# A change to a kernel

A Trainium2 kernel in raw Bass. Each change is traced through the code before it is run; then its result is given, and at the end why.

## The inputs

From the reference program:

~~~python
kernel_name = 'mk_audio_tower_d1_tok_aud1d768_r4_af593a'
~~~

The reference program's inputs, by name, type and shape:

~~~text
x: float32 [4, 120000]
L0_tok_cw0: float32 [128, 1, 10]
L0_tok_cb0: float32 [128]
L0_tok_gw0: float32 [128]
L0_tok_gb0: float32 [128]
L0_tok_cw1: float32 [128, 128, 3]
L0_tok_cb1: float32 [128]
L0_tok_gw1: float32 [128]
L0_tok_gb1: float32 [128]
L0_tok_cw2: float32 [128, 128, 3]
L0_tok_cb2: float32 [128]
L0_tok_gw2: float32 [128]
L0_tok_gb2: float32 [128]
L0_tok_cw3: float32 [128, 128, 3]
L0_tok_cb3: float32 [128]
L0_tok_gw3: float32 [128]
L0_tok_gb3: float32 [128]
L0_tok_cw4: float32 [128, 128, 3]
L0_tok_cb4: float32 [128]
L0_tok_gw4: float32 [128]
L0_tok_gb4: float32 [128]
L0_tok_cw5: float32 [128, 128, 2]
L0_tok_cb5: float32 [128]
L0_tok_gw5: float32 [128]
L0_tok_gb5: float32 [128]
L0_tok_pw: float32 [192, 128]
L0_tok_pb: float32 [192]
L0_attn_W_Q: float32 [12, 192, 64]
L0_attn_b_Q: float32 [12, 64]
L0_attn_W_K: float32 [12, 192, 64]
L0_attn_b_K: float32 [12, 64]
L0_attn_W_V: float32 [12, 192, 64]
L0_attn_b_V: float32 [12, 64]
L0_attn_W_O: float32 [12, 64, 192]
L0_attn_b_O: float32 [192]
L0_ffn_gate_w: float32 [192, 8]
L0_ffn_gate_b: float32 [8]
L0_ffn_w1: float32 [8, 192, 768]
L0_ffn_b1: float32 [8, 768]
L0_ffn_w2: float32 [8, 768, 192]
L0_ffn_b2: float32 [8, 192]
~~~

## The kernel

This version passes the check below. Parts that the changes do not touch are left out, as marked.

~~~python
from contextlib import ExitStack
import numpy as np
import concourse.bass as bass
from concourse import mybir
BATCH, SAMPLES = 4, 120000
COLS, PITCH = 125, 126
ROWS = [192, 96, 48, 24, 12, 6]
CONV_LAYERS, CH, GROUP = 6, 128, 4
TAPS0, STRIDE0 = 10, 5
PER_COL = SAMPLES // COLS
SUB, NBLK = 6, 32
WIN = STRIDE0 * (SUB - 1) + TAPS0
WSCALE = 64.0
BLK_STEP = SUB * STRIDE0
D, HEADS, DH, EXPERTS, FF = 192, 12, 64, 8, 768
D1 = D - 128
PAIRS = HEADS // 2
TOK = ROWS[5] * COLS
SEQ = TOK - 1
TT = -(-TOK // 128)
LASTM = TOK - 128 * (TT - 1)
TILES = BATCH * TT
SLOT_TILES = (BATCH * SEQ + EXPERTS * 127) // 128
ROW = 2 * D + 1
NO_TOKEN = 1 << 20
EPS = 1e-5
SCALE = DH ** -0.5
MASKED = -8.0e5
ACT_ENGINE, DVE_ENGINE = "act", "dve"
def tile_rows(i):
    return LASTM if i == TT - 1 else 128
def tower_jobs():
    jobs = []
    t = 0
    for j in range(8):
        jobs += [("conv0", (j, i), (ACT_ENGINE,)) for i in range(3)]
        while t < ROWS[1] // 8 and min(16 * t + 16, ROWS[0] - 1) // 24 <= j - 1:
            jobs.append(("conv", (1, 8 * t, (4, 4)), (ACT_ENGINE,)))
            t += 1
    while t < ROWS[1] // 8:
        jobs.append(("conv", (1, 8 * t, (4, 4)), (ACT_ENGINE,)))
        t += 1
    jobs.append(("group", (1,), (DVE_ENGINE,)))
    for layer in range(2, CONV_LAYERS):
        r = 0
        while r < ROWS[layer]:
            cut = (3, 3) if layer == 5 else (4, 4) if ROWS[layer] - r >= 8 else (4,)
            jobs.append(("conv", (layer, r, cut), (ACT_ENGINE,)))
            r += sum(cut)
        jobs.append(("group", (layer,), (DVE_ENGINE,)))
    jobs += [("embed", (0,), (DVE_ENGINE,)), ("embed", (1,), (DVE_ENGINE,))]
    jobs += [("xtr", (0,), (DVE_ENGINE,)), ("xtr", (1,), (ACT_ENGINE,)), ("xtr", (2,), (DVE_ENGINE,))]
    jobs += [("q", (), (ACT_ENGINE,)), ("k", (), (ACT_ENGINE,)), ("v", (), (ACT_ENGINE,))]
    jobs += [("s", (k,), (ACT_ENGINE,)) for k in range(2)]
    return jobs
PROBS = 3
Z_AT = TT * 128
STEPS = 2 * TT
def pair_jobs(last):
    jobs = []
    for k in range(STEPS):
        ahead = k + 2
        if ahead < STEPS:
            jobs.append(("s", (ahead,), (ACT_ENGINE,)))
        elif ahead == STEPS + 1 and not last:
            jobs.append(("s", (STEPS,), (ACT_ENGINE,)))
        if k in (TT - 1, TT) and not last:
            jobs.append(("q" if k == TT - 1 else "k", (), (ACT_ENGINE,)))
        jobs.append(("pt", (k,), (DVE_ENGINE, ACT_ENGINE) if k % TT >= 4 else (DVE_ENGINE,)))
        if k:
            jobs.append(("z", (k - 1,), (ACT_ENGINE,)))
    if not last:
        jobs.append(("s", (STEPS + 1,), (ACT_ENGINE,)))
    jobs.append(("z", (STEPS - 1,), (ACT_ENGINE,)))
    if not last:
        jobs.append(("v", (), (ACT_ENGINE,)))
    jobs.append(("zt", (), (DVE_ENGINE,)))
    return jobs
def samples_jobs():
    return [("xt", (0,), (DVE_ENGINE,)), ("xt", (1,), (DVE_ENGINE,)), ("gram", (), (DVE_ENGINE,)),
            ("taps", (), (DVE_ENGINE,)), ("chan", (), (DVE_ENGINE,)), ("group", (0,), (DVE_ENGINE,))]
def post_jobs():
    jobs = [("wo", (0,), (DVE_ENGINE,)), ("wo", (1,), (DVE_ENGINE,))]
    xt0, xt1, gram, taps, chan, group = samples_jobs()
    jobs += [xt0, xt1, gram, ("tr", (0,), (DVE_ENGINE,)), ("tr", (1,), (ACT_ENGINE,)), taps,
             ("gate", (), (DVE_ENGINE,)), chan, group]
    return jobs
def setup_jobs():
    jobs = [("cwt", (l,), (DVE_ENGINE,)) for l in range(1, CONV_LAYERS)]
    jobs += [("cw0t", (), (ACT_ENGINE,)), ("pwt", (), (ACT_ENGINE,))] + samples_jobs()
    return jobs + [("pad", (), (ACT_ENGINE,))] * (-len(jobs) % 4)
SETUP, TOWER, PAIR, LAST_PAIR, POST, MOE = range(6)
JOBS = {SETUP: setup_jobs(), TOWER: tower_jobs(), PAIR: pair_jobs(False), LAST_PAIR: pair_jobs(True),
        POST: post_jobs()}
def ring_length(phase):
    return sum(job[0] != "z" for job in JOBS[phase])
while (ring_length(TOWER) + ring_length(LAST_PAIR) + ring_length(POST)) % 4:
    JOBS[POST].append(("pad", (), (DVE_ENGINE,)))
assert ring_length(SETUP) % 4 == 0 and ring_length(PAIR) % 4 == 0
PHASES = (SETUP, TOWER, PAIR, LAST_PAIR, POST)
def ring_positions(phase):
    positions, r, of_pt = [], 0, {}
    for kind, args, _ in JOBS[phase]:
        if kind == "z":
            positions.append(of_pt[args])
            continue
        if kind == "pt":
            of_pt[args] = r
        positions.append(r)
        r += 1
    return positions
RING = {f: ring_positions(f) for f in PHASES}
RING0 = {SETUP: 0, TOWER: 0, PAIR: ring_length(TOWER), LAST_PAIR: ring_length(TOWER),
         POST: ring_length(TOWER) + ring_length(LAST_PAIR)}
def slot_of(phase, n):
    return RING0[phase] + RING[phase][n]
def readers(phase, engine):
    return sum(engine in job[2] for job in JOBS[phase])
NORM_CHUNKS = {1: [9] + [8] * 10 + [7], 2: [9] + [8] * 4 + [7], 3: [9, 8, 7], 4: [9, 3], 5: [6]}
SPLITS = [(0, d) for d in range(24)] + [(l, c) for l in range(1, 5) for c in range(len(NORM_CHUNKS[l]))]
STAGES = 4
def low_engine(layer, piece):
    if layer == 0:
        return DVE_ENGINE if piece % 3 == 2 else "pool"
    return "pool" if piece % 2 else DVE_ENGINE
COUNTS = {
    "ps_full": tuple(len(JOBS[f]) for f in PHASES),
    "act_freed": tuple(readers(f, ACT_ENGINE) for f in PHASES),
    "dve_freed": tuple(readers(f, DVE_ENGINE) for f in PHASES),
    "x_loaded": (32, 32, 0, 0, 0),
    "var_ready": (1, CONV_LAYERS, 0, 0, 2),
    "rstd_ready": (1, CONV_LAYERS, 0, 0, 2),
    "x_split": (2, 0, 0, 0, 1),
    "channel_stats": (1, CONV_LAYERS - 1, 0, 0, 1),
    "affine_ready": (1, CONV_LAYERS - 1, 0, 0, 1),
    "norm_done": (0, sum(len(c) for c in NORM_CHUNKS.values()), 0, 0, 0),
    "hi_done": (0, len(SPLITS), 0, 0, 0),
    "lo_dve": (0, sum(low_engine(*u) == DVE_ENGINE for u in SPLITS), 0, 0, 0),
# ... lines 139 to 149 left out
    "head1_stacked": (0, 64, 64, 0, 0),
    "smax_done": (0, 2, STEPS, STEPS - 2, 0),
    "rinv_ready": (0, 0, STEPS, STEPS, 0),
    "h1_ready": (0, 0, 0, 0, 1),
    "scratch_stored": (16, 0, 0, 0, 64),
    "dve_step": (14, 35, STEPS, STEPS - 2, 16),
}
def lows(engine, unit):
    return sum(low_engine(*u) == engine for u in SPLITS[:SPLITS.index(unit) + 1])
def split_unit_of(layer, row):
    if layer == 0:
        return (0, 3 * (row // 24) + 2)
    return (layer, next(c for c in range(len(NORM_CHUNKS[layer])) if row < sum(NORM_CHUNKS[layer][:c + 1])))
def at(sem, phase, k, b=None, pr=None):
    setup, *each = COUNTS[sem]
    tower, pair, last_pair, post = each
    before_last = tower + (PAIRS - 1) * pair
# ... lines 167 to 175 left out
def act_order(phase):
    order, held = [], None
    for n, (kind, args, who) in enumerate(JOBS[phase]):
        if ACT_ENGINE not in who:
            continue
        if kind == "s" and phase in (PAIR, LAST_PAIR):
            if held is not None:
                order.append(held)
            held = n
            continue
        order.append(n)
        if kind == "z" and held is not None:
            order.append(held)
            held = None
    assert held is None
    return order
ACT_ORDER = {f: act_order(f) for f in PHASES}
def freed(phase, engine, n):
    if engine == ACT_ENGINE and phase in (PAIR, LAST_PAIR):
        return ACT_ORDER[phase].index(n) + 1
    return sum(engine in job[2] for job in JOBS[phase][:n + 1])
def norm_chunk_of(layer, row):
    before = sum(len(NORM_CHUNKS[i]) for i in range(1, layer))
    edge = 0
    for n, rows in enumerate(NORM_CHUNKS[layer]):
        edge += rows
        if row < edge:
            return before + n + 1
def job_index(phase, kind, args):
    return next(n for n, job in enumerate(JOBS[phase]) if job[0] == kind and job[1] == args)
def exp_done(phase, k):
    if k < 2 and phase != TOWER:
        return k - 1
    return freed(phase, ACT_ENGINE, job_index(phase, "s", (k,)))
def transposed_before(phase, k):
    if k < 0:
        return job_index(PAIR, "pt", (k + STEPS,)) + 1 - len(JOBS[PAIR])
    return job_index(phase, "pt", (k,)) + 1
def audio_tower(nc, ins, out):
    fp32, fp16, bf16, i32 = mybir.dt.float32, mybir.dt.float16, mybir.dt.bfloat16, mybir.dt.int32
    ALU, ACT, AX = mybir.AluOpType, mybir.ActivationFunctionType, mybir.AxisListType
    h1_dram = nc.dram_tensor("h1_scratch", (TILES, 128, D), fp32, kind="Internal").ap()
    x2_dram = nc.dram_tensor("x2_scratch", (TILES, 128, D), fp32, kind="Internal").ap()
    slot_dram = nc.dram_tensor("slot_scratch", (SLOT_TILES * 128, ROW), fp32, kind="Internal").ap()
    ctx = ExitStack()
    with ctx:
        def sb(name, shape, dt=fp32):
            return ctx.enter_context(nc.sbuf_tensor(name, shape, dt))
        def sem(name):
            return ctx.enter_context(nc.semaphore(name))
# ... lines 226 to 267 left out
        neg_half = sb("neg_half", [128, TT])
        smax = sb("smax", [128, STEPS])
        nmax = sb("nmax", [128, STEPS])
        rsum = sb("rsum", [128, STEPS])
        rinv = sb("rinv", [128, STEPS])
        logits = sb("logits", [128, TT, EXPERTS])
        pick = sb("pick", [128, TT, EXPERTS])
# ... lines 275 to 278 left out
        xt = sb("xt", [3 * WIN, NBLK, PITCH], fp16)
        H0, Y1 = (ROWS[0] + 1) * PITCH, (ROWS[1] + 1) * PITCH
        STAGE = 8 * PITCH
        ARENA = H0 + Y1 + STAGES * STAGE
        arena = sb("arena", [128, ARENA])
        stage = arena[:, H0 + Y1:ARENA].rearrange("p (s n) -> p s n", s=STAGES)
        def rows_at(first, layer):
            return arena[:, first:first + (ROWS[layer] + 1) * PITCH]
        Y2, Y3, Y4, Y5 = Y1, H0 + 49 * PITCH, 30 * PITCH, H0 + 80 * PITCH
        ys = [None, rows_at(H0, 1), rows_at(Y2, 2), rows_at(Y3, 3), rows_at(Y4, 4), rows_at(Y5, 5)]
        hs = []
        for l, first in enumerate((0, 0, H0, 0, H0)):
            both = rows_at(first, l).bitcast(fp16)
            n = (ROWS[l] + 1) * PITCH
            hs.append((both[:, 0:n], both[:, n:2 * n]))
        cursor = [0]
        def take(n):
            a = arena[:, cursor[0]:cursor[0] + n]
            cursor[0] += n
            return a
# ... lines 299 to 329 left out
        before = take(128)
# ... lines 331 to 351 left out
        for _ in range(2):
            xtile.append(take(D))
            rest.append(take(D + 1))
            xe0.append(take(128))
            xe1.append(take(128))
            hid.append(take(FF))
            hidt.append(take(FF).rearrange("p (c t) -> p c t", c=FF // 128))
            out_tile.append(take(D))
        assert cursor[0] <= ARENA - EXPERTS * (FF + PAIRS * D + D), cursor[0]
        ps = ctx.enter_context(nc.psum_tensor("ps", [128, 8 * 512], fp32))
        def slot(n):
            return ps[:, (n % 4) * 1024:(n % 4 + 1) * 1024]
        def bank(n, i):
            return ps[:, (n % 4) * 1024 + 512 * i:(n % 4) * 1024 + 512 * i + 512]
        S = {name: sem(name) for name in COUNTS}
# ... lines 367 to 383 left out
        N_CONSTS = 15
        N_MOE_CONSTS = 12
        block = ctx.enter_context(nc.Block())
        def wait(eng, name, phase, k, b=None, pr=None):
            assert at(name, phase, k, 0, 0) > 0, (name, phase, k)
            eng.wait_ge(S[name], at(name, phase, k, b, pr))
        def first_layer_rows(a, piece):
            j, i = piece // 3, piece % 3
            rows = a[:, 24 * j * PITCH:24 * (j + 1) * PITCH].rearrange("p (k m c) -> p m k c", m=SUB, c=PITCH)
            return rows[:, 2 * i:2 * i + 2, :, :]
        def split_views(layer, piece):
            if layer == 0:
                src = stage[:, piece % STAGES, :].rearrange("p (m k c) -> p m k c", m=2, c=PITCH)
                return src, first_layer_rows(hs[0][0], piece), first_layer_rows(hs[0][1], piece)
            r = sum(NORM_CHUNKS[layer][:piece])
            cut = slice(r * PITCH, (r + NORM_CHUNKS[layer][piece]) * PITCH)
            return ys[layer][:, cut], hs[layer][0][:, cut], hs[layer][1][:, cut]
        n_weight_dmas = 0
        @block.sync
        def _(sp):
            nonlocal n_weight_dmas
            def load(dst, src):
                nonlocal n_weight_dmas
                sp.dma_start(dst, src, allow_slow_non_contiguous=True).then_inc(weights_loaded, 16)
                n_weight_dmas += 1
            def col(a):
                return a.rearrange("(p a) -> p a", a=1)
# ... lines 411 to 424 left out
            for n, name in enumerate("QKV"):
                for hh in range(2):
                    load(bqkv[DH * hh:DH * hh + DH, n, :],
                         ins[f"L0_attn_b_{name}"].rearrange("(a h) m -> h m a", h=2)[hh, :, :])
            def load_pair(pr):
                for n, name in enumerate("QKV"):
                    w = ins[f"L0_attn_W_{name}"].rearrange("(a h) d m -> a d h m", h=2)
                    for buf, rows in ((wqkv0, (0, 128)), (wqkv1[0:D1], (128, D)), (wqkv1[D1:128], (128, D))):
                        if isinstance(pr, int):
                            src = w[pr, rows[0]:rows[1], :, :]
                        else:
                            src = w[bass.ds(pr, 1), rows[0]:rows[1], :, :].rearrange("a d h m -> (a d) h m")
                        sp.dma_start(buf[:, n, :].rearrange("p (h m) -> p h m", h=2), src
                                     ).then_inc(S["w_loaded"], 16)
            def stack_heads(phase, b, pr=None):
                wait(sp, "parts_ready", phase, 1, b, pr)
                for hh in range(2):
                    if hh == 1 and phase == PAIR:
                        wait(sp, "ps_full", phase, job_index(phase, "s", (STEPS - 1,)) + 1, b, pr)
                    rows = slice(DH * hh, DH * hh + DH)
                    for part in range(2):
                        half = slice(DH * part, DH * part + DH)
                        sp.dma_start(q_stack[half, hh, :], q_parts[rows, part, :]
                                     ).then_inc(S[f"head{hh}_stacked"], 16)
                        sp.dma_start(k_stack[half, hh, :, :], k_parts[rows, :, :]
                                     ).then_inc(S[f"head{hh}_stacked"], 16)
            load_pair(0)
            sp.wait_ge(S["w_split"], 1)
# ... lines 453 to 457 left out
            def store_tokens(b):
                wait(sp, "h1_ready", POST, 1, b)
                for src, dst in ((h, h1_dram), (xn, x2_dram)):
                    full = dst[bass.ds(b * TT, TT - 1), :, :].rearrange("t p d -> p t d")
                    sp.dma_start(full, src[:, 0:TT - 1, :]).then_inc(S["scratch_stored"], 16)
                    last = dst[bass.ds(b * TT + TT - 1, 1), 0:LASTM, :].rearrange("t p d -> p t d")
                    sp.dma_start(last, src[0:LASTM, TT - 1:TT, :]).then_inc(S["scratch_stored"], 16)
# ... lines 465 to 478 left out
            def load_experts(some):
                for e in some:
                    sp.dma_start(w1b[0:D1, e, :], ins["L0_ffn_w1"][e, 128:D, :]).then_inc(experts_loaded, 16)
                    sp.dma_start(w2[:, e, :, :], ins["L0_ffn_w2"][e, :, :].rearrange("(c p) d -> p c d", p=128)
                                 ).then_inc(experts_loaded, 16)
# ... lines 484 to 509 left out
            def load_x(i, par, first=False):
                j = i * 2 + par
                if not first:
                    sp.wait_ge(xt_full, j - 1)
                sp.dma_start(xtile[par], slot_dram[bass.ds(j * 128, 128), 0:D]).then_inc(xtile_loaded[par], 16)
            def load_rest(i, par, first=False):
                j = i * 2 + par
                if not first:
                    sp.wait_ge(out_scattered[par], i * 16)
                    sp.wait_ge(scatter_begun[par], i)
                sp.dma_start(rest[par], slot_dram[bass.ds(j * 128, 128), D:ROW]).then_inc(rest_loaded[par], 16)
# ... lines 521 to 541 left out
            def const(ins_, wait_last=True):
                steps[0] += 1
                ins_.then_inc(consts_ready, 1)
                if wait_last:
                    pool.wait_ge(consts_ready, steps[0])
# ... lines 547 to 566 left out
            def load_samples(b):
                x = ins["x"][b:b + 1, :] if isinstance(b, int) else ins["x"][bass.ds(b, 1), :]
                rows = x.rearrange("a (p n) -> (a p) n", n=PER_COL)
                pool.dma_start(xa[0:COLS, 0:PER_COL], rows).then_inc(S["x_loaded"], 16)
                pool.dma_start(xa[0:COLS - 1, PER_COL:PER_COL + STRIDE0], rows[1:COLS, 0:STRIDE0]
                               ).then_inc(S["x_loaded"], 16)
# ... lines 573 to 585 left out
            def group_rstd(phase, k, b=None):
                wait(pool, "var_ready", phase, k, b)
                g.tensor_tensor(tmp[:, 2:3], tmp[:, 1:2], neg_half[:, 0:1], ALU.pow).then_inc(S["rstd_ready"], 1)
            def split_next(b, pr):
                wait(pool, "head1_stacked", PAIR, 0, b, pr)
                once = ones_col[:, :].to_broadcast([128, TOK])
                for kind, full, parts in (("q", q_full, q_parts), ("k", k_full, k_parts)):
                    wait(pool, "act_freed", PAIR, freed(PAIR, ACT_ENGINE, job_index(PAIR, kind, ())), b, pr)
                    g.tensor_tensor(parts[:, 0, :], full, once, ALU.mult).then_inc(S[f"{kind}_high"], 1)
                    wait(pool, f"{kind}_high", PAIR, 1, b, pr)
                    last = g.tensor_tensor(parts[:, 1, :], full, parts[:, 0, :], ALU.subtract)
                last.then_inc(S["parts_ready"], 1)
# ... lines 598 to 602 left out
                def low_parts(layer):
                    for unit in SPLITS:
                        if unit[0] == layer and low_engine(*unit) == "pool":
                            wait(pool, "hi_done", TOWER, SPLITS.index(unit) + 1, b)
                            src, high, low = split_views(*unit)
                            g.tensor_tensor(low, src, high, ALU.subtract).then_inc(S["lo_pool"], 1)
# ... lines 609 to 628 left out
            def moe_const(ins_):
                steps[0] += 1
                ins_.then_inc(moe_consts, 1)
                pool.wait_ge(moe_consts, steps[0])
# ... lines 633 to 657 left out
            def scatter_out(i, par):
                j = i * 2 + par
                pool.wait_ge(rest_loaded[par], i * 16 + 16)
                pool.wait_ge(y_taken, j + 1)
                g.tensor_tensor(carry[:, par:par + 1], ones_col[:, :], ones_col[:, :], ALU.mult
                                ).then_inc(scatter_begun[par], 1)
                pool.indirect_dma_start(out=out.rearrange("b s d -> (b s) d"),
                                        out_offset=bass.IndirectOffsetOnAxis(
                                            ap=rest[par][:, D:D + 1].bitcast(mybir.dt.uint32), axis=0),
                                        in_=out_tile[par], in_offset=None, bounds_check=BATCH * SEQ - 1,
                                        oob_is_err=False).then_inc(out_scattered[par], 16)
# ... lines 669 to 673 left out
        def _(act):
            a = nc.scalar
            def jobs_of(phase):
                for n in ACT_ORDER[phase]:
                    kind, args, who = JOBS[phase][n]
                    yield slot_of(phase, n), n, kind, args
# ... lines 680 to 687 left out
                else:
                    a.activation(spare[:, n + 10:n + 11], bank(g, 0)[:, 0:1], ACT.Copy).then_inc(S["act_freed"], 1)
            def normalise(layer, b):
                wait(act, "affine_ready", TOWER, layer, b)
                r = 0
                for rows in NORM_CHUNKS[layer]:
                    src = ys[layer][:, r * PITCH:(r + rows) * PITCH]
                    dst = src
                    if layer == 5:
                        src = src.rearrange("p (r c) -> p r c", c=PITCH)[:, :, 0:COLS]
                        dst = h5t.rearrange("p (c r) -> p r c", r=rows)
                    a.activation(dst, src, ACT.Gelu_apprx_tanh, bias=affine[:, 1:2], scale=affine[:, 0:1]
                                 ).then_inc(S["norm_done"], 1)
                    r += rows
            def attention_job(phase, g, n, kind, args, b, pr=None):
                if kind == "s":
                    (k,) = args
                    i, k_ = k % TT, k % STEPS
                    m = tile_rows(i)
                    if phase != TOWER:
                        wait(act, "ps_full", phase, transposed_before(phase, k - PROBS), b, pr)
                    wait(act, "smax_done", phase, k + 1 if phase == TOWER else k - 1, b, pr)
                    a.activation(prob[k % PROBS][0:m, 0:128 * i + m], slot(g)[0:m, 0:128 * i + m], ACT.Exp,
                                 bias=nmax[0:m, k_:k_ + 1], scale=SCALE, accum_out=rsum[0:m, k_:k_ + 1]
                                 ).then_inc(S["act_freed"], 1)
                    return
                wait(act, "ps_full", phase, n + 1, b, pr)
                if kind in ("q", "k"):
                    if phase == PAIR:
                        wait(act, "parts_ready", phase, 0, b, pr)
                    dst, w = (q_parts, 0) if kind == "q" else (k_parts, 1)
                    src = slot(g).rearrange("p (k n) -> p k n", k=2)[:, :, 0:TOK // 2]
                    bias = bqkv[:, w, 0:1] if phase == TOWER else bqkv[:, w, bass.ds(pr + 1, 1)]
                    full = q_full if kind == "q" else k_full
                    if phase == TOWER:
                        a.activation(dst[:, 0, :].rearrange("p (k n) -> p k n", k=2), src, ACT.Identity, bias=bias,
                                     scale=1.0 / WSCALE)
                    a.activation(full.rearrange("p (k n) -> p k n", k=2), src, ACT.Identity, bias=bias,
                                 scale=1.0 / WSCALE).then_inc(S["act_freed"], 1)
                elif kind == "v":
                    src = slot(g).rearrange("p (t c) -> p t c", c=128)
                    a.activation(vt[:, 0:TT, :], src[:, 0:TT, :], ACT.Copy, scale=1.0 / WSCALE
                                 ).then_inc(S["act_freed"], 1)
                elif kind == "pt":
                    (k,) = args
                    i = k % TT
                    m = tile_rows(i)
                    src = slot(g).rearrange("p (t c) -> p t c", c=128)
                    if i == 4:
                        a.activation(probt[k % 2][:, 4, 0:m], src[:, 4, 0:m], ACT.Copy
                                     ).then_inc(S["act_freed"], 1)
                    else:
                        a.activation(probt[k % 2][:, 4:6, 0:m], src[:, 4:6, 0:m], ACT.Copy
                                     ).then_inc(S["act_freed"], 1)
                else:
                    assert kind == "z"
                    (k,) = args
                    i, hh = k % TT, k // TT
                    m = tile_rows(i)
                    wait(act, "rinv_ready", phase, k + 1, b, pr)
                    a.activation(z[0:m, i, DH * hh:DH * hh + DH], slot(g)[0:m, Z_AT:Z_AT + DH], ACT.Copy,
                                 scale=rinv[0:m, k:k + 1]).then_inc(S["act_freed"], 1)
            with act.Fori(0, BATCH) as b:
                layer = 0
                for g, n, kind, args in jobs_of(TOWER):
                    if kind == "conv":
                        if args[0] > 1 and args[1] == 0:
                            normalise(args[0] - 1, b)
                        layer, r, cut = args
                        wait(act, "ps_full", TOWER, n + 1, b)
                        rows = cut[0]
                        dst = ys[layer][:, r * PITCH:(r + sum(cut)) * PITCH]
                        src = slot(g).rearrange("p (k n) -> p k n", k=2)[:, 0:len(cut), 0:rows * PITCH]
                        a.activation(dst.rearrange("p (k n) -> p k n", k=len(cut)), src, ACT.Identity,
                                     scale=1.0 / WSCALE).then_inc(S["act_freed"], 1)
                    elif kind == "conv0":
# ... lines 764 to 798 left out
            def take_hidden(j, par):
                act.wait_ge(hid_full, j + 1)
                src = slot(1 + par).rearrange("p (k n) -> p k n", k=2)[:, :, 0:FF // 2]
                a.activation(hid[par].rearrange("p (k n) -> p k n", k=2), src, ACT.Gelu).then_inc(hid_taken, 1)
            def take_hidt_end(j, par):
                act.wait_ge(hidt_full, j + 1)
                a.activation(hidt[par][:, 4:6, :], bank(1 + par, 1)[:, 0:256].rearrange("p (c t) -> p c t", c=2),
                             ACT.Copy).then_inc(hidt_taken_act, 1)
# ... lines 807 to 814 left out
        def _(dve):
            v = nc.vector
            state = {"phase": SETUP, "n": 0, "b": None, "pr": None}
            def enter(phase, b=None, pr=None):
                state.update(phase=phase, n=0, b=b, pr=pr)
            def step(ins_):
                state["n"] += 1
                ins_.then_inc(S["dve_step"], 1)
                dve.wait_ge(S["dve_step"], at("dve_step", state["phase"], state["n"], state["b"], state["pr"]))
            def carry_wait():
                v.memset(spare[:, 3:4], 0.0)
            def leave():
                index = PHASES.index(state["phase"])
                assert state["n"] == COUNTS["dve_step"][index], (index, state["n"])
            v.memset(xa[:, :], 0.0).then_inc(S["x_split"], 1)
            v.memset(cw0pad, 0.0).then_inc(pads_ready, 1)
# ... lines 831 to 859 left out
            def group_stats(layer, pieces, b):
                step(last_bn[0])
                carry_wait()
                step(v.bn_aggr(mv[:, :], bn[:, 0:pieces, :].rearrange("p n s -> p (n s)")))
                step(v.tensor_tensor(ms[:, 0:1], mv[:, 0:1], channel_par[:, 0, layer:layer + 1], ALU.add))
                v.scalar_tensor_tensor(out=ms[:, 1:2], in0=ms[:, 0:1], scalar=ms[:, 0:1], in1=mv[:, 1:2],
                                       op0=ALU.mult, op1=ALU.add).then_inc(S["channel_stats"], 1)
# ... lines 867 to 911 left out
            def take_token_rows(g, part, in1, last_inc=True):
                if part == 0:
                    for k in range(2):
                        last = v.tensor_tensor(h[:, 2 * k:2 * k + 2, :],
                                               bank(g, k)[:, 0:2 * D].rearrange("p (t d) -> p t d", t=2),
                                               in1(2 * k, 2, 128), ALU.add)
                else:
                    v.tensor_tensor(h[:, 4, :], bank(g, 0)[:, 0:D], in1(4, 1, 128), ALU.add)
                    last = v.tensor_tensor(h[0:LASTM, 5, :], bank(g, 0)[0:LASTM, D:2 * D], in1(5, 1, LASTM),
                                           ALU.add)
                last.then_inc(S["dve_freed"], 1)
            def halo(layer, b):
                r = ROWS[layer] * PITCH
                high, low = hs[layer]
                v.tensor_copy(high[:, r:r + PITCH], high[:, 1:1 + PITCH])
                v.tensor_copy(low[:, r:r + PITCH], low[:, 1:1 + PITCH]).then_inc(S["halo_done"], 1)
            def split(unit, b):
                src, high, low = split_views(*unit)
                n = SPLITS.index(unit) + 1
                v.tensor_copy(high, src).then_inc(S["hi_done"], 1)
                if low_engine(*unit) == DVE_ENGINE:
                    dve.wait_ge(S["hi_done"], at("hi_done", TOWER, n, b))
                    v.tensor_tensor(low, src, high, ALU.subtract).then_inc(S["lo_dve"], 1)
            def wait_split(unit, b):
                wait(dve, "hi_done", TOWER, SPLITS.index(unit) + 1, b)
                for engine, name in ((DVE_ENGINE, "lo_dve"), ("pool", "lo_pool")):
                    if lows(engine, unit):
                        wait(dve, name, TOWER, lows(engine, unit), b)
            def attention_job(phase, n, kind, args, b, pr=None):
                g = slot_of(phase, n)
                wait(dve, "ps_full", phase, n + 1, b, pr)
                if kind in ("q", "k"):
                    wait(dve, "act_freed", phase, freed(phase, ACT_ENGINE, n), b, pr)
                    full, dst = (q_full, q_parts) if kind == "q" else (k_full, k_parts)
                    last = v.tensor_tensor(dst[:, 1, :], full, dst[:, 0, :], ALU.subtract)
                    if kind == "k":
                        last.then_inc(S["parts_ready"], 1)
                elif kind == "s":
                    (k,) = args
                    i, k_ = k % TT, k % STEPS
                    m = tile_rows(i)
                    step(v.reduce_max(smax[0:m, k_:k_ + 1], slot(g)[0:m, 0:128 * i + m], AX.X))
                    v.tensor_scalar(nmax[0:m, k_:k_ + 1], smax[0:m, k_:k_ + 1], -SCALE, None, ALU.mult
                                    ).then_inc(S["smax_done"], 1)
                elif kind == "pt":
                    (k,) = args
                    i = k % TT
                    m = tile_rows(i)
                    src = slot(g).rearrange("p (t c) -> p t c", c=128)
                    w = min(i + 1, 4)
                    v.tensor_copy(probt[k % 2][:, 0:w, 0:m], src[:, 0:w, 0:m]).then_inc(S["dve_freed"], 1)
                    wait(dve, "act_freed", phase, exp_done(phase, k), b, pr)
                    v.reciprocal(rinv[0:m, k:k + 1], rsum[0:m, k:k + 1]).then_inc(S["rinv_ready"], 1)
                else:
                    assert kind == "zt"
                    a = PAIRS - 1 if pr is None else pr
                    dst = zt[:, a, 0:TOK] if pr is None else zt[:, bass.ds(a, 1), 0:TOK].rearrange("p a t -> p (a t)")
                    bias = bqkv[:, 2, a:a + 1] if pr is None else bqkv[:, 2, bass.ds(a, 1)]
                    v.tensor_scalar(dst, slot(g)[:, 0:TOK], bias, None, ALU.add).then_inc(S["dve_freed"], 1)
            last_bn = [None]
            def split_samples(phase, b=None):
                wait(dve, "x_loaded", phase, 32 if phase == SETUP else 0, b)
                main = xa[:, 0:PER_COL].rearrange("p (n k) -> p n k", k=BLK_STEP)
                tail = xa[:, BLK_STEP:BLK_STEP + PER_COL].rearrange("p (n k) -> p n k", k=BLK_STEP)[:, :, 0:WIN - BLK_STEP]
                v.tensor_copy(xstack[:, :, 0:BLK_STEP], main)
                step(v.tensor_copy(xstack[:, :, BLK_STEP:WIN], tail))
                v.tensor_tensor(xstack[:, :, WIN:WIN + BLK_STEP], main, xstack[:, :, 0:BLK_STEP], ALU.subtract)
                v.tensor_tensor(xstack[:, :, WIN + BLK_STEP:2 * WIN], tail, xstack[:, :, BLK_STEP:WIN], ALU.subtract)
                v.tensor_copy(xstack[:, :, 2 * WIN:3 * WIN], xstack[:, :, 0:WIN]).then_inc(S["x_split"], 1)
            def samples_job(phase, n, b=None):
# ... lines 982 to 995 left out
                elif kind == "chan":
                    wait(dve, "ps_full", phase, n + 1, b)
                    count = float(COLS * ROWS[0] - 1)
                    bias = channel_par[:, 0, 0:1]
                    v.tensor_scalar(ms[:, 0:1], bank(g, 0)[:, TAPS0:TAPS0 + 1], 1.0 / count, bias, ALU.mult,
# ... lines 1001 to 1019 left out
            with dve.Fori(0, BATCH) as b:
                enter(TOWER, b)
                pieces = 0
                for n, (kind, args, who) in enumerate(JOBS[TOWER]):
# ... lines 1024 to 1027 left out
                    elif kind == "group":
# ... lines 1029 to 1032 left out
                        if 1 <= layer <= 4:
                            r = 0
                            for c, rows in enumerate(NORM_CHUNKS[layer]):
                                wait(dve, "norm_done", TOWER, norm_chunk_of(layer, r), b)
                                split((layer, c), b)
                                r += rows
                            if layer < 4:
                                wait_split((layer, 0), b)
                                halo(layer, b)
                    elif kind == "conv":
                        layer, r, cut = args
                        if layer == 1 and r == 0:
                            wait_split((0, 0), b)
                            halo(0, b)
                        wait(dve, "act_freed", TOWER, freed(TOWER, ACT_ENGINE, n), b)
                        rows = ys[layer].rearrange("p (r c) -> p r c", c=PITCH)
                        for c in cut:
                            if r + c == ROWS[layer]:
                                v.bn_stats(bn[:, pieces, :], rows[:, r:r + c - 1, 0:COLS])
                                last_bn[0] = v.bn_stats(bn[:, pieces + 1, :], rows[:, r + c - 1, 0:COLS - 1])
# ... lines 1053 to 1127 left out
            def chain(ins_):
                total[0] += 1
                ins_.then_inc(S["dve_step"], 1)
                dve.wait_ge(S["dve_step"], at("dve_step", MOE, total[0]))
# ... lines 1132 to 1157 left out
            def take_xt(j, par):
                dve.wait_ge(xt_full, j + 1)
                v.tensor_copy(xe0[par], bank(0, par)[:, 0:128])
                v.tensor_copy(xe1[par][0:D1, :], bank(0, par)[0:D1, 128:256]).then_inc(xt_taken, 1)
            def take_hidt(j, par):
                dve.wait_ge(hidt_full, j + 1)
                v.tensor_copy(hidt[par][:, 0:4, :], bank(1 + par, 0).rearrange("p (c t) -> p c t", c=4)
                              ).then_inc(hidt_taken_dve, 1)
            def take_y(i, par, first=False):
                j = i * 2 + par
                dve.wait_ge(y_full, j + 1)
                dve.wait_ge(rest_loaded[par], i * 16 + 16)
                if not first:
                    dve.wait_ge(out_scattered[par], i * 16)
                v.tensor_tensor(out_tile[par], bank(3, par)[:, 0:D], rest[par][:, 0:D], ALU.add
                                ).then_inc(y_taken, 1)
            def two_tiles(i, first=False, last=False):
                j = i * 2
                take_hidt(j, 0)
                take_xt(j + 2, 0)
                if not last:
                    take_xt(j + 3, 1)
                take_hidt(j + 1, 1)
                take_y(i, 0, first)
                take_y(i, 1, first)
# ... lines 1183 to 1191 left out
        def _(pe):
# ... lines 1193 to 1214 left out
            def carry_wait(g):
                t.transpose(bank(g, 0)[:, 384:512], ident[:, :], ident[:, :])
# ... lines 1217 to 1219 left out
                def before(n):
                    kinds = ["xt", "gram", "taps", "chan", "group"]
                    return job_index(phase, kinds[kinds.index(kind) - 1], ())
# ... lines 1223 to 1286 left out
            def token_transposes(g, part):
                for i in range(TT):
                    m = tile_rows(i)
                    if part == 0:
                        last = t.transpose(slot(g)[:, 128 * i:128 * i + m], xn[0:m, i, 0:128], ident[0:m, 0:m])
                    else:
                        last = t.transpose(slot(g)[0:D1, 128 * i:128 * i + m], xn[0:m, i, 128:D], ident[0:m, 0:m])
                return last
            def projection_terms(w, cols):
                x_high, x_low, x_rest = (xt_parts[:, a, cols] for a in range(3))
                return [(w0_parts[:, 0, w, :], x_high), (w0_parts[:, 0, w, :], x_low),
                        (w0_parts[:, 1, w, :], x_high), (w1_high[:, w, :], x_rest),
                        (w1_low[:, w, :], xt_parts[0:D1, 2, cols])]
            def attention_job(phase, n, kind, args, b, pr=None):
# ... lines 1301 to 1308 left out
                        wait(pe, "act_freed", TOWER, freed(TOWER, ACT_ENGINE, n - 1), b)
                    w = 0 if kind == "q" else 1
                    for k in range(2):
                        cols = slice(k * TOK // 2, (k + 1) * TOK // 2)
                        terms = projection_terms(w, cols)
                        for m, (weights, x) in enumerate(terms):
                            last = t.matmul(bank(g, k)[:, 0:TOK // 2], weights, x, start=m == 0,
                                            stop=m == len(terms) - 1)
                elif kind == "v":
                    for i in range(TT):
                        m = tile_rows(i)
                        terms = projection_terms(2, slice(128 * i, 128 * i + m))
                        for k, (weights, x) in enumerate(terms):
                            last = t.matmul(slot(g)[0:m, 128 * i:128 * i + 128], x, weights, start=k == 0,
                                            stop=k == len(terms) - 1)
                elif kind == "s":
                    (k,) = args
                    i, hh = k % TT, k % STEPS // TT
                    m = tile_rows(i)
                    if k in (0, STEPS):
                        wait(pe, "head0_stacked", phase, 64, b, pr)
                    if k == TT:
                        wait(pe, "head1_stacked", phase, 0, b, pr)
                    q = q_stack[:, hh, 128 * i:128 * i + m]
                    end = 128 * i + m
                    for lo in range(0, end, 512):
                        hi = min(lo + 512, end)
                        diagonal = lo <= 128 * i < hi
                        t.matmul(slot(g)[0:m, lo:hi], q, k_stack[:, hh, 0, lo:hi], start=True, stop=False)
                        last = t.matmul(slot(g)[0:m, lo:hi], q, k_stack[:, hh, 1, lo:hi], start=False,
                                        stop=not diagonal)
                        if diagonal:
                            last = t.matmul(slot(g)[0:m, 128 * i:end], ident_b[0:m, 0:m], causal_b[0:m, 0:m],
                                            start=False, stop=True)
                elif kind == "pt":
                    (k,) = args
                    i = k % TT
                    m = tile_rows(i)
                    wait(pe, "act_freed", phase, exp_done(phase, k), b, pr)
                    for c in range(i + 1):
                        kk = tile_rows(c)
                        last = t.transpose(slot(g)[0:kk, 128 * c:128 * c + m],
                                           prob[k % PROBS][0:m, 128 * c:128 * c + kk], ident[0:m, 0:m])
                elif kind == "z":
                    (k,) = args
                    i, hh = k % TT, k // TT
                    m = tile_rows(i)
                    if k == 0:
                        wait(pe, "act_freed", phase, 0, b, pr)
                    done = job_index(phase, "pt", (k,))
                    wait(pe, "dve_freed", phase, freed(phase, DVE_ENGINE, done), b, pr)
                    if i >= 4:
                        wait(pe, "act_freed", phase, freed(phase, ACT_ENGINE, done), b, pr)
                    for c in range(i + 1):
                        kk = tile_rows(c)
                        last = t.matmul(slot(g)[0:m, Z_AT:Z_AT + DH], probt[k % 2][0:kk, c, 0:m],
                                        vt[0:kk, c, DH * hh:DH * hh + DH], start=c == 0, stop=c == i)
                else:
                    assert kind == "zt"
                    done = job_index(phase, "z", (STEPS - 1,))
                    wait(pe, "act_freed", phase, freed(phase, ACT_ENGINE, done), b, pr)
                    for i in range(TT):
                        m = tile_rows(i)
                        last = t.transpose(slot(g)[:, 128 * i:128 * i + m], z[0:m, i, :], ident[0:m, 0:m])
                last.then_inc(S["ps_full"], 1)
            with pe.Fori(0, BATCH) as b:
                for n, (kind, args, who) in enumerate(JOBS[TOWER]):
# ... lines 1376 to 1386 left out
                    elif kind == "group":
                        wait(pe, "channel_stats", TOWER, args[0], b)
                        last = t.matmul(bank(g, 0)[:, 0:2], group_avg[:, :], ms[:, :], start=True, stop=True)
                    elif kind == "conv":
                        layer, r, cut = args
                        taps = 2 if layer == 5 else 3
                        parts = [a.rearrange("p (r c) -> p r c", c=PITCH) for a in hs[layer - 1]]
                        terms = [(tap, w, 0) for tap in range(taps) for w in (0, 1)]
                        terms += [(tap, 0, 1) for tap in range(taps)]
                        for k, c in enumerate(cut):
                            need = 2 * (r + c) - 2 + taps - 1
                            if need >= ROWS[layer - 1]:
                                wait(pe, "halo_done", TOWER, layer, b)
                                need = ROWS[layer - 1] - 1
                            unit = split_unit_of(layer - 1, need)
                            wait(pe, "hi_done", TOWER, SPLITS.index(unit) + 1, b)
                            for tap, w, x in terms:
                                if (tap, w, x) == (0, 0, 1):
                                    for engine, name in ((DVE_ENGINE, "lo_dve"), ("pool", "lo_pool")):
                                        wait(pe, name, TOWER, lows(engine, unit), b)
                                f = 2 * r + tap
                                last = t.matmul(bank(g, k)[:, 0:c * PITCH].rearrange("p (r c) -> p r c", c=PITCH),
                                                cwt[layer][:, w, tap, :], parts[x][:, f:f + 2 * c - 1:2, :],
                                                start=(tap, w, x) == terms[0], stop=(tap, w, x) == terms[-1])
                            r += c
                    elif kind == "embed":
                        if args[0] == 0:
                            wait(pe, "norm_done", TOWER, 24, b)
                        tiles = range(4) if args[0] == 0 else range(4, TT)
                        for q, i in enumerate(tiles):
                            m = tile_rows(i)
                            last = t.matmul(bank(g, q // 2)[0:m, (q % 2) * D:(q % 2 + 1) * D],
                                            h5t[:, 128 * i:128 * i + m], pwt[:, :], start=True, stop=True)
                    else:
                        assert kind == "xtr"
                        if args[0] == 0:
                            wait(pe, "xn_ready", TOWER, 1, b)
                        for i in range(TT):
                            m = tile_rows(i)
                            last = t.transpose(bank(g, 0).bitcast(fp16)[:, 128 * i:128 * i + m],
                                               xn_parts[0:m, i, args[0], :], ident_h[0:m, 0:m])
                    last.then_inc(S["ps_full"], 1)
                with pe.Fori(0, PAIRS - 1) as pr:
                    for n, (kind, args, who) in enumerate(JOBS[PAIR]):
                        attention_job(PAIR, n, kind, args, b, pr)
# ... lines 1432 to 1473 left out
            def make_xt(i, par):
                pe.wait_ge(xtile_loaded[par], i * 16 + 16)
                t.transpose(bank(0, par)[:, 0:128], xtile[par][:, 0:128], ident[:, :])
                t.transpose(bank(0, par)[0:D1, 128:256], xtile[par][:, 128:D], ident[:, :]).then_inc(xt_full, 1)
# ... lines 1478 to 1490 left out
            def make_hidt(j, par):
                pe.wait_ge(hid_taken, j + 1)
                for c in range(FF // 128):
                    last = t.transpose(slot(1 + par)[:, 128 * c:128 * c + 128], hid[par][:, 128 * c:128 * c + 128],
                                       ident[:, :])
                last.then_inc(hidt_full, 1)
            def make_y(e, j, par, first=False):
                pe.wait_ge(hidt_taken_dve, j + 1)
                pe.wait_ge(hidt_taken_act, j + 1)
                if not first:
                    pe.wait_ge(y_taken, j - 1)
                dst = bank(3, par)[:, 0:D]
                for c in range(FF // 128):
                    w = w2[:, bass.ds(e, 1), c, :].rearrange("p a d -> p (a d)")
                    t.matmul(dst, hidt[par][:, c, :], w, start=c == 0, stop=False)
                t.matmul(dst, ones[0:1, :], b2[0:1, bass.ds(e, 1), :].rearrange("p a d -> p (a d)"), start=False,
                         stop=True).then_inc(y_full, 1)
            def expert_of(j):
                return pe.value_load(tile_expert[0:1, bass.ds(j, 1)] if not isinstance(j, int)
                                     else tile_expert[0:1, j:j + 1], min_val=0, max_val=EXPERTS - 1)
            def two_tiles(i, first=False, last=False):
                j = i * 2
                experts = [expert_of(j), expert_of(j + 1)]
                make_hidden(experts[0], j, 0, first)
                make_hidden(experts[1], j + 1, 1, first)
                make_hidt(j, 0)
                make_xt(i + 1, 0)
                if not last:
                    make_xt(i + 1, 1)
                make_hidt(j + 1, 1)
                make_y(experts[0], j, 0, first)
                make_y(experts[1], j + 1, 1, first)
# ... lines 1523 to 1535 left out
_INS = (["x"] + [f"L0_tok_{p}{l}" for l in range(CONV_LAYERS) for p in ("cw", "cb", "gw", "gb")]
        + ["L0_tok_pw", "L0_tok_pb"] + [f"L0_attn_{p}_{q}" for q in "QKVO" for p in ("W", "b")]
        + ["L0_ffn_gate_w", "L0_ffn_gate_b", "L0_ffn_w1", "L0_ffn_b1", "L0_ffn_w2", "L0_ffn_b2"])
def kernel(**inputs):
# ... lines 1540 to 1543 left out
    for name in _INS:
        a = np.ascontiguousarray(inputs[name])
        arrays[f"in_{name}"] = a
        args[name] = nc.dram_tensor(f"in_{name}", a.shape, mybir.dt.from_np(a.dtype), kind="ExternalInput").ap()
    out = nc.dram_tensor("out", (BATCH, SEQ, D), mybir.dt.float32, kind="ExternalOutput").ap()
# ... lines 1549 to 1552 left out
~~~

## The check

Each version is built for the chip and then run in the instruction-level simulator with its race detector on. The run must end, and the outputs must be finite and agree with the reference within bounds. A version can fail by a data race, a semaphore race, a deadlock, NaN or inf, wrong values, a read of memory that it has not written, or a refusal by the build. The simulator fills memory that was never written with NaN and refuses most reads of bytes that still belong to an earlier tile. The race detector takes semaphore waits and drains, with what follows from them, as order. Queue order serves between TensorE's matmuls and transposes, except in the row-tile case below; on another engine it does not order a compute instruction's write after an earlier compute instruction's read, whatever the distance. It also counts as data races, when nothing orders them, two engines on one PSUM bank and 32-partition quadrant, reads included; two matmuls from different row tiles of one tiling mode into one bank and quadrant; and two Pool instructions in which different Q7 cores both read or both write the same 16 partitions, the cores being counted from each operand's start partition. A wait on an engine's compute instruction covers its earlier compute instructions. Most reads of SBUF or PSUM bytes last written under another tensor's name are refused, padding included.

## Change 1, to the kernel above

~~~diff
--- before.py
+++ after.py
@@ -37,14 +37,15 @@
         while t < ROWS[1] // 8 and min(16 * t + 16, ROWS[0] - 1) // 24 <= j - 1:
             jobs.append(("conv", (1, 8 * t, (4, 4)), (ACT_ENGINE,)))
             t += 1
-    while t < ROWS[1] // 8:
+    while t < ROWS[1] // 8 - 1:
         jobs.append(("conv", (1, 8 * t, (4, 4)), (ACT_ENGINE,)))
         t += 1
+    jobs += [("conv", (1, r, (4,)), (ACT_ENGINE,)) for r in (ROWS[1] - 8, ROWS[1] - 4)]
     jobs.append(("group", (1,), (DVE_ENGINE,)))
     for layer in range(2, CONV_LAYERS):
         r = 0
         while r < ROWS[layer]:
-            cut = (3, 3) if layer == 5 else (4, 4) if ROWS[layer] - r >= 8 else (4,)
+            cut = (3, 3) if layer == 5 else (2, 2) if r == 0 else (4, 4) if ROWS[layer] - r >= 8 else (4,)
             jobs.append(("conv", (layer, r, cut), (ACT_ENGINE,)))
             r += sum(cut)
         jobs.append(("group", (layer,), (DVE_ENGINE,)))
@@ -55,6 +56,7 @@
     return jobs
 PROBS = 3
 Z_AT = TT * 128
+TILE_ORDER = (0, 4, 1, 5, 2, 3)
 STEPS = 2 * TT
 def pair_jobs(last):
     jobs = []
@@ -66,7 +68,7 @@
             jobs.append(("s", (STEPS,), (ACT_ENGINE,)))
         if k in (TT - 1, TT) and not last:
             jobs.append(("q" if k == TT - 1 else "k", (), (ACT_ENGINE,)))
-        jobs.append(("pt", (k,), (DVE_ENGINE, ACT_ENGINE) if k % TT >= 4 else (DVE_ENGINE,)))
+        jobs.append(("pt", (k,), (DVE_ENGINE, ACT_ENGINE) if TILE_ORDER[k % TT] >= 4 else (DVE_ENGINE,)))
         if k:
             jobs.append(("z", (k - 1,), (ACT_ENGINE,)))
     if not last:
@@ -116,7 +118,7 @@
     return RING0[phase] + RING[phase][n]
 def readers(phase, engine):
     return sum(engine in job[2] for job in JOBS[phase])
-NORM_CHUNKS = {1: [9] + [8] * 10 + [7], 2: [9] + [8] * 4 + [7], 3: [9, 8, 7], 4: [9, 3], 5: [6]}
+NORM_CHUNKS = {1: [5, 4] + [8] * 10 + [7], 2: [5, 4] + [8] * 4 + [7], 3: [5, 4, 8, 7], 4: [6, 6], 5: [6]}
 SPLITS = [(0, d) for d in range(24)] + [(l, c) for l in range(1, 5) for c in range(len(NORM_CHUNKS[l]))]
 STAGES = 4
 def low_engine(layer, piece):
@@ -702,7 +704,7 @@
             def attention_job(phase, g, n, kind, args, b, pr=None):
                 if kind == "s":
                     (k,) = args
-                    i, k_ = k % TT, k % STEPS
+                    i, k_ = TILE_ORDER[k % TT], k % STEPS
                     m = tile_rows(i)
                     if phase != TOWER:
                         wait(act, "ps_full", phase, transposed_before(phase, k - PROBS), b, pr)
@@ -730,7 +732,7 @@
                                  ).then_inc(S["act_freed"], 1)
                 elif kind == "pt":
                     (k,) = args
-                    i = k % TT
+                    i = TILE_ORDER[k % TT]
                     m = tile_rows(i)
                     src = slot(g).rearrange("p (t c) -> p t c", c=128)
                     if i == 4:
@@ -742,7 +744,7 @@
                 else:
                     assert kind == "z"
                     (k,) = args
-                    i, hh = k % TT, k // TT
+                    i, hh = TILE_ORDER[k % TT], k // TT
                     m = tile_rows(i)
                     wait(act, "rinv_ready", phase, k + 1, b, pr)
                     a.activation(z[0:m, i, DH * hh:DH * hh + DH], slot(g)[0:m, Z_AT:Z_AT + DH], ACT.Copy,
@@ -948,14 +950,14 @@
                         last.then_inc(S["parts_ready"], 1)
                 elif kind == "s":
                     (k,) = args
-                    i, k_ = k % TT, k % STEPS
+                    i, k_ = TILE_ORDER[k % TT], k % STEPS
                     m = tile_rows(i)
                     step(v.reduce_max(smax[0:m, k_:k_ + 1], slot(g)[0:m, 0:128 * i + m], AX.X))
                     v.tensor_scalar(nmax[0:m, k_:k_ + 1], smax[0:m, k_:k_ + 1], -SCALE, None, ALU.mult
                                     ).then_inc(S["smax_done"], 1)
                 elif kind == "pt":
                     (k,) = args
-                    i = k % TT
+                    i = TILE_ORDER[k % TT]
                     m = tile_rows(i)
                     src = slot(g).rearrange("p (t c) -> p t c", c=128)
                     w = min(i + 1, 4)
@@ -1323,7 +1325,7 @@
                                             stop=k == len(terms) - 1)
                 elif kind == "s":
                     (k,) = args
-                    i, hh = k % TT, k % STEPS // TT
+                    i, hh = TILE_ORDER[k % TT], k % STEPS // TT
                     m = tile_rows(i)
                     if k in (0, STEPS):
                         wait(pe, "head0_stacked", phase, 64, b, pr)
@@ -1342,7 +1344,7 @@
                                             start=False, stop=True)
                 elif kind == "pt":
                     (k,) = args
-                    i = k % TT
+                    i = TILE_ORDER[k % TT]
                     m = tile_rows(i)
                     wait(pe, "act_freed", phase, exp_done(phase, k), b, pr)
                     for c in range(i + 1):
@@ -1351,7 +1353,7 @@
                                            prob[k % PROBS][0:m, 128 * c:128 * c + kk], ident[0:m, 0:m])
                 elif kind == "z":
                     (k,) = args
-                    i, hh = k % TT, k // TT
+                    i, hh = TILE_ORDER[k % TT], k // TT
                     m = tile_rows(i)
                     if k == 0:
                         wait(pe, "act_freed", phase, 0, b, pr)
@@ -1411,7 +1413,7 @@
                             r += c
                     elif kind == "embed":
                         if args[0] == 0:
-                            wait(pe, "norm_done", TOWER, 24, b)
+                            wait(pe, "norm_done", TOWER, COUNTS["norm_done"][1], b)
                         tiles = range(4) if args[0] == 0 else range(4, TT)
                         for q, i in enumerate(tiles):
                             m = tile_rows(i)
~~~

### Trace

1. The diff, hunk by hunk.
 - `tower_jobs`: the layer-1 tail becomes two `(4,)` jobs at rows 88 and 92; layers 2 to 4 start with `(2, 2)`. Touches PSUM slots, `ps_full`, `act_freed`, `bn` pieces.
 - `TILE_ORDER = (0, 4, 1, 5, 2, 3)`, new constant.
 - `pair_jobs`: ACT's share of `pt` moves to steps whose tile is 4 or 5.
 - `NORM_CHUNKS`: layers 1 to 3 split 9 into 5, 4; layer 4 becomes 6, 6. Touches `norm_done`, `hi_done`, `lo_dve`, `lo_pool`.
 - ACT `s`, `pt`, `z`; DVE `s`, `pt`; PE `s`, `pt`, `z`: tile index through `TILE_ORDER`. Touches `prob`, `probt`, `smax`, `nmax`, `rsum`, `z`.
 - `embed`: the wait constant 24 becomes `COUNTS["norm_done"][1]`.

2. Layer-1 jobs. In the j loop, t stops at 10: for j=7, t=9 gives 160//24=6 and t=10 gives 176//24=7, above 6. The second loop then adds t=10 (rows 80 to 87), and the two single jobs cover 88 to 91 and 92 to 95. Row 92 has `need`=2*96-2+2=192, so it waits `halo_done` 1 and uses row 191. No row is lost.

3. Layers 2 to 5. Layer 2: (2,2), five (4,4), (4,) = 48. Layer 3: (2,2), two (4,4), (4,) = 24. Layer 4: (2,2), (4,4) = 12. Layer 5: (3,3) = 6. ACT uses `rows = cut[0]`; with (2,2) it reads columns 0:252 in each bank, and PE wrote `0:c * PITCH` = 252 in each. Legal and fully written. `normalise` still fires once per layer, since only one job has row 0.

4. Do the `bn` pieces fit? Layer 1: 22+2+1=25, as before. Layer 2: 2+10+1+1=14 against 13 before. Layers 3 and 4 give 8 and 5. The 25 of layer 1 already fits `bn`. Two-row pieces hold 250 elements; pieces of 375 and 124 elements were already aggregated. The last cut still has 4 or 3 rows, so `r + c - 1` is non-empty.

5. Could `dve_step` counts (35 in TOWER) include one step per conv? The old tower had 24 convs, and five groups take at least 3 steps each plus two `s` steps: 41, more than 35. So convs are not stepped, and the constant is unaffected by the three extra convs.

6. Chunk sums: 5+4+80+7=96, 5+4+32+7=48, 5+4+8+7=24, 6+6=12. Chunk counts 13, 7, 4, 2, 1 total 27, so the embed wait is 27; the old 24 was 12+6+3+2+1. `SPLITS` becomes 24+26=50 and `COUNTS["hi_done"]`, `lo_dve` follow it. The `lo_pool` count lies in the left-out lines 139 to 149.

7. Is any convolution row read before its split? Layer 2, first cut: need 4, chunk 0 holds rows 0 to 4. Second cut: need 8, chunk 1 ends at 8. Then 16 and 24, chunk ends 16 and 24. Last: need 96, halo wait 2, then row 95 in chunk 12. Layer 5: needs 5 and 11, chunk ends 5 and 11. The low halves wait `lows(engine, unit)`, cumulative over the same list. `halo` reads elements 1 to 126, rows 0 and 1, inside chunk 0, after `wait_split((layer, 0), b)`. These close.

8. Arena aliases: `hs[2]` overlays `ys[1]`. A layer-2 split follows `norm_done` of layer 2, which follows all layer-2 convs; the last of these waits on high and low counts through (1,12), Pool's included. So every read of `ys[1]` precedes the overwrite. `hs[4]` over `hs[2]` follows by the same chain through layer 4's affine.

9. Ring lengths. Old tower ring 63 plus LAST_PAIR 23 plus POST 11 = 97, with three pads. New tower ring 66, total 100, so no POST pads remain. `RING0[PAIR]` becomes 66, slot 2, and PAIR stays at 28. `slot_of`, `readers` and `freed` derive from the lists. Could a pad have contributed to the fixed POST step count 16? DVE's pad body is left out; the printed ACT pad increments only its freed semaphore. That stays a residual risk, not a finding.

10. ACT order in PAIR: s2, pt1, z0, s3, z1, s4, pt3, z2, s5, z3, s6, q, z4, s7, k, z5, s8, pt7, z6, s9, z7, s10, pt9, z8, s11, z9, z10, s12, z11, s13, v. Is there a cycle? PE runs s2, pt0, s3, pt1, z0, s4, pt2, z1, s5, pt3. PE `pt1` needs `exp_done`=0 in this phase. ACT `pt1` needs only that transpose. PE `pt3` needs s3's Exp, which precedes ACT `pt3`. Mid trip: PE `pt7` needs s7 (done before `k`), and its slot (ring 17) was s8's (13), whose Exp precedes ACT `pt7`. Late: `pt9` (ring 21) follows `pt7` (17), freed by z7, earlier on ACT. Last: s13 (25) follows pt9 (21), and z9 is issued before it. No cycle on the printed waits; `slot_free` is partly left out.

11. Are the ACT lookups consistent? PE `z` calls `freed(phase, ACT_ENGINE, done)` for `i >= 4`, now k=1, 3, 7, 9; exactly those jobs list ACT, so `index(n)` succeeds. `COUNTS["act_freed"]` keeps four such jobs per pair.

12. Buffers by step. For k=3, tile 5, m=110: `prob[0]` is written 0:750 by Exp, PE transposes 110 rows, ACT copies chunks 4:6, DVE chunks 0:4, so the two engines use different banks. `probt[1]` was last read by z1, issued on PE before pt3, and both copiers wait on pt3's `ps_full`. Tower s1 is now tile 4: 640 columns, two banks, diagonal in the second; PAIR's pt1 reads the same 640. `prob` reuse is guarded by `transposed_before(phase, k - PROBS)`, independent of the tile.

13. Does ACT's chunk-5 copy read unwritten PSUM on partitions 110 to 127? Columns 640 to 749 of the slot were written by (4,4) convs, columns 512 to 1015 on all partitions, on consecutive ring slots in layer 1. Written, and PE reads only `0:kk` rows of `probt`. This closes despite the slot shift.

14. Statistics: `smax`, `nmax`, `rsum`, `rinv` columns stay indexed by k, with m from the same tile in every engine. `z` is indexed by tile, the order is a permutation, and `zt` waits for the last z on ACT. Both heads use the same order, and head 1 still begins at k=6 for `head1_stacked`.

15. Forecast: a pass. No printed line gives a fault. The riskiest new access is ACT's early copy of tile 4 at k=1, closed by PE's `wait(pe, "act_freed", phase, freed(phase, ACT_ENGINE, done), b, pr)` before z. Residual doubts are the vanished POST pads and the unseen `lo_pool` count.

Verdict before the run: it passes the check (chance of passing: 85 in 100).

### Result

The version passed the check.

## Why change 1 passed

A near version failed with a data race:

~~~text
RaceCondition: Single-core race (core 0)
WRITE(arena) without proper synchronization with prior op READ(arena) which is PE instruction #645, but this WRITE is only synchronized with PE instructions through #644.
Prior Instruction I-4537 :  PE Matmult wait:S[norm_done]>=R[PE_tmp_4534] out=[dt.float32@ps_set:[[4096, 128], [1, 192]]] in=[dt.float32@pwt_set:[[192, 128], [1, 192]], dt.float32@arena_set:[[40572, 128], [1, 128]]] start_tensor_calc=True stop_tensor_calc=True tile_size=(128, 128) tile_position=(0, 0) 
[cut]
~~~

From that version to this one:

~~~diff
--- before.py
+++ after.py
@@ -1414,5 +1414,5 @@
                     elif kind == "embed":
                         if args[0] == 0:
-                            wait(pe, "norm_done", TOWER, 24, b)
+                            wait(pe, "norm_done", TOWER, COUNTS["norm_done"][1], b)
                         tiles = range(4) if args[0] == 0 else range(4, TT)
                         for q, i in enumerate(tiles):
~~~

The place most easily broken is a constant. The new `NORM_CHUNKS` makes 13 + 7 + 4 + 2 + 1 = 27 `norm_done` increments per batch, where the old lists made 12 + 6 + 3 + 2 + 1 = 24. The layer-5 chunk is the last increment, and it is the one that writes `h5t`, which the embed matmul reads. `wait(pe, "norm_done", TOWER, COUNTS["norm_done"][1], b)` asks for 27, so PE reads `h5t` only after that Gelu.

The near version differs only by keeping 24 there. In the new lists 24 is the end of layer 3 (13 + 7 + 4), so the wait says nothing about layer 5. Its message names the PE Matmult that waits on `norm_done`, reads 128 `arena` columns with `pwt`, and is not ordered with a later `arena` write. That write is likely the ACT Gelu into `h5t` in `normalise`; the message does not name the writer's instruction. The deciding rule, from the check and the message, is that a read and a write of the same bytes on two engines need an ordering wait. In the old kernel 24 was the full total, which protected the read.

The other printed counts that the change moves are computed from the job lists (with `TILE_ORDER`), `NORM_CHUNKS` and `SPLITS`. On a chip the near version would risk reading stale `h5t` (not run).

The trace in hindsight. The forecast was right. Step 6 decided it: it recounts 27 against 24. But it checks only the number and does not say that 24 would free PE before `h5t` is written; the last step names ACT's tile-4 copy as riskiest instead.

Step 13 is false in "on consecutive ring slots in layer 1" as cover for the four slots: layer 1's longest run of (4,4) jobs is three, rows 64 to 87. Layer 2's five (4,4) jobs in a row do cover all four slots, so its closing stands.

The pass settles, for the checker, the doubts resting on left-out lines: the vanished POST pads (step 9), `slot_free` (step 10) and the `lo_pool` count (step 6).

To carry over. When a change splits work into more chunks, recompute every literal semaphore target that meant "all chunks done": a stale total becomes an intermediate count and stops covering the last producer.
